# A change to a kernel

A Trainium2 kernel in Tile. Each change is traced through the code before it is run; then its result is given, and at the end why.

## The kernel

This version passes the check below.

~~~python
from contextlib import ExitStack
import concourse.bass as bass
import concourse.tile as tile
from concourse import mybir
from concourse.masks import make_identity
from concourse._compat import with_exitstack
FP = mybir.dt.float32
FR = mybir.dt.float32r
AF = mybir.ActivationFunctionType
ALU = mybir.AluOpType
AX = mybir.AxisListType
P = 128
N = 64
D = 512
K = D // P
HP = 4
TT = 4
T = TT * P
Q, B32 = 4, 32
X_PAIRS = 5
PS_MM = 5
EPS = 1e-5
class Split:
    def __init__(self, hi, lo):
        self.hi, self.lo = hi, lo
    def __getitem__(self, i):
        return Split(self.hi[i], self.lo[i])
@with_exitstack
def kernel_body(ctx: ExitStack, tc: tile.TileContext, a: dict, out: bass.AP):
    nc = tc.nc
    x_d, adj_d, adjT_d, mask_d = a["x"], a["adj"], a["adjT"], a["nodemask"]
    n_tok = x_d.shape[0]
    n_blk = n_tok // T
    const = ctx.enter_context(tc.tile_pool(name="const", bufs=1))
    wpool = ctx.enter_context(tc.tile_pool(name="weights", bufs=1))
    big = ctx.enter_context(tc.tile_pool(name="big", bufs=2))
    med = ctx.enter_context(tc.tile_pool(name="med", bufs=2))
    small = ctx.enter_context(tc.tile_pool(name="small", bufs=2))
    dram = ctx.enter_context(tc.tile_pool(name="dram", bufs=1, space=bass.MemoryType.DRAM))
    ps_mm = ctx.enter_context(tc.tile_pool(name="ps_mm", bufs=PS_MM, space=bass.MemoryType.PSUM))
    ps_sc = ctx.enter_context(tc.tile_pool(name="ps_sc", bufs=8 - PS_MM, space=bass.MemoryType.PSUM))
    def psum(name: str, shape=None):
        return ps_mm.tile(shape or [P, D], FP, tag="mm", name=name)
    def matmul3(ps, u, v, start: bool, stop: bool):
        nc.tensor.matmul(ps, u.hi, v.hi, start=start, stop=False)
        nc.tensor.matmul(ps, u.hi, v.lo, start=False, stop=False)
        nc.tensor.matmul(ps, u.lo, v.hi, start=False, stop=stop)
    def split_into(s, src):
        nc.scalar.copy(s.hi, src)
        nc.vector.tensor_tensor(s.lo, src, s.hi.bitcast(FP), ALU.subtract)
    def split_tile(pool, shape, tag: str, name: str, **kw):
        return Split(
            pool.tile(shape, FR, tag=f"{tag}h", name=f"{name}h", **kw),
            pool.tile(shape, FR, tag=f"{tag}l", name=f"{name}l", **kw),
        )
    xs = {}
    def load_x(l: int, i: int):
        x = big.tile([P, 2, D], FP, tag="x", name=f"x{l}_{i}", bufs=X_PAIRS)
        nc.sync.dma_start(x, x_pair(x_d, i) if l == 0 else xs[l, i])
        return x
    def x_pair(d, i: int):
        return d[2 * i * P : 2 * (i + 1) * P, :].rearrange("(t p) d -> p t d", p=P)
    def load_adj(l: int, b: int):
        d = adj_d if l in (0, 2) else adjT_d
        t = med.tile([P, TT, N], FP, tag="adj", name=f"adj{l}_{b}", bufs=3)
        nc.sync.dma_start(t, d[b * T : (b + 1) * T, :].rearrange("(t p) j -> p t j", p=P))
        return t
    n_raw = [0]
    def raw(name: str, k: int):
        n_raw[0] += 1
        w = wpool.tile([P, D], FP, tag="raw", name=f"raw{n_raw[0]}_{name}_{k}", bufs=3)
        nc.sync.dma_start(w, a[name][k * P : (k + 1) * P, :])
        return w
    def weight_slot(slot: int, name: str):
        return split_tile(wpool, [P, K, D], f"w{slot}", f"w_{name}")
    def weight(slot: int, name: str):
        w = weight_slot(slot, name)
        for k in range(K):
            split_into(w[:, k, :], raw(name, k))
        return w
    def column(name: str):
        c = const.tile([P, K], FP, tag=name, name=name)
        nc.sync.dma_start(c, a[name])
        return c
    def row(slot: int, name: str, src=None):
        r = const.tile([P, D], FP, tag=f"row{slot}", name=f"row_{name}")
        nc.sync.dma_start(r, (a[name] if src is None else src).to_broadcast([P, D]))
        return r
    def raw_pair(slot: int, u: str, v: str):
        w = split_tile(wpool, [P, K, D], f"w{slot}", f"raw_{u}_")
        pair = w.hi.bitcast(FP), w.lo.bitcast(FP)
        for k in range(K):
            for t, name in zip(pair, (u, v)):
                nc.sync.dma_start(t[:, k, :], a[name][k * P : (k + 1) * P, :])
        return pair
    def product_weight(slot: int, u, v, name: str):
        w = weight_slot(slot, name)
        pm = [psum(f"pw_{name}_{m}") for m in range(K)]
        for k in range(K):
            for m in range(K):
                nc.tensor.matmul(
                    pm[m], u[:, k, m * P : (m + 1) * P], v[:, k, :],
                    start=(k == 0), stop=(k == K - 1),
                )
        for m in range(K):
            split_into(w[:, m, :], pm[m])
        return w
    def spread(c, name: str):
        s = med.tile([P, K, P], FP, tag="h", name=f"spread_{name}")
        nc.vector.tensor_copy(s, c.unsqueeze(2).to_broadcast([P, K, P]))
        return s
    def rows_of(cs, w, name: str):
        ss = [spread(c, f"{name}{i}") for i, c in enumerate(cs)]
        ps = [psum(f"row_{name}{i}") for i in range(len(cs))]
        for k in range(K):
            wk = raw(w, k) if isinstance(w, str) else w[:, k, :]
            for s, p in zip(ss, ps):
                nc.tensor.matmul(p, s[:, k, :], wk, start=(k == 0), stop=(k == K - 1))
        return ps
    ident = const.tile([P, P], FP, tag="ident", name="ident")
    make_identity(nc, ident)
    ones_bd = const.tile([P, P], FP, tag="ones_bd", name="ones_bd")
    nc.gpsimd.memset(ones_bd, 0.0)
    for g in range(2):
        h = slice(g * N, (g + 1) * N)
        nc.vector.memset(ones_bd[h, h], 1.0)
    neghalf = const.tile([P, 2], FP, tag="neghalf", name="neghalf")
    nc.gpsimd.memset(neghalf, -0.5)
    bds = []
    for i in range(1):
        s = split_tile(const, [P, TT, P], f"bd{i}", f"bd{i}")
        nc.gpsimd.memset(s.hi.bitcast(FP), 0.0)
        nc.gpsimd.memset(s.lo.bitcast(FP), 0.0)
        bds.append(s)
    pbds = []
    for i in range(1):
        e = const.tile([P, HP, 2, P], FP, tag=f"pbd{i}", name=f"pbd{i}")
        nc.gpsimd.memset(e, 0.0)
        pbds.append(e)
    turn = {"bd": 0, "pbd": 0}
    def next_of(kind: str, buffers):
        turn[kind] += 1
        return buffers[turn[kind] % len(buffers)]
    dot_rows, add_rows = {}, {}
    class Block:
        pass
    dots = {}
    hqs = {}
    def normalise(l: int, i: int, x):
        n = f"{l}_{i}"
        stats = small.tile([P, 2, 6], FP, tag="stats", name=f"stats_{n}", bufs=2)
        mv = small.tile([P, 2, 2], FP, tag="mv", name=f"mv_{n}", bufs=2)
        for t in range(2):
            nc.vector.bn_stats(stats[:, t, :], x[:, t, :])
            nc.vector.bn_aggr(mv[:, t, :], stats[:, t, :])
        ve = small.tile([P, 2], FP, tag="ve", name=f"ve_{n}", bufs=2)
        nc.vector.tensor_scalar(ve, mv[:, :, 1], EPS, None, ALU.add)
        rstd = small.tile([P, 2], FP, tag="rstd", name=f"rstd_{n}", bufs=2)
        nc.gpsimd.tensor_tensor(rstd, ve, neghalf, ALU.pow)
        nmr = small.tile([P, 2], FP, tag="nmr", name=f"nmr_{n}", bufs=2)
        nc.vector.scalar_tensor_tensor(nmr, mv[:, :, 0], -1.0, rstd, ALU.mult, ALU.mult)
        if i == 0 and l in dot_rows:
            dots[l] = const.tile([P, 2, n_tok // P], FP, tag="dots", name=f"dots{l}")
        hq = med.tile([P, 2, D], FP, tag="hq", name=f"hq_{n}", bufs=2)
        for t in range(2):
            h = med.tile([P, D], FP, tag="h", name=f"h_{n}_{t}", bufs=2)
            nc.scalar.activation(
                h, x[:, t, :], AF.Relu, bias=nmr[:, t : t + 1], scale=rstd[:, t : t + 1]
            )
            for j, r in enumerate(dot_rows.get(l, ())):
                nc.vector.tensor_tensor_reduce(
                    hq[:, t, :], h, r, 1.0, 0.0, ALU.mult, ALU.add,
                    accum_out=dots[l][:, j, 2 * i + t : 2 * i + t + 1],
                )
            nc.vector.transpose(
                hq[:, t, :].rearrange("p (r k c) -> p r k c", r=Q, k=K),
                h.rearrange("p (k r f) -> p r k f", k=K, r=Q),
            )
        b, j = i // 2, i % 2
        if j == 0:
            hqs[l, b] = dram.tile(
                [TT, Q, B32, Q, D // Q], FP, tag=f"hq{l}_{b}", name=f"hq{l}_{b}"
            )
        nc.sync.dma_start(
            hqs[l, b][2 * j : 2 * j + 2].rearrange("t q f r c -> (q f) t (r c)"), hq
        )
    def tile_of(x, t: int):
        return x[t // 2][:, t % 2, :]
    finished = []
    def finish(l: int, b: int, t: int, x):
        if l == 3:
            nc.sync.dma_start(out[(b * TT + t) * P : (b * TT + t + 1) * P, :], tile_of(x, t))
        elif t % 2:
            finished.append((l, (b * TT + t) // 2, x[t // 2]))
    def flush():
        while finished:
            prepare_next(*finished.pop(0))
    def prepare_next(l: int, i: int, x):
        normalise(l + 1, i, x)
        if l + 1 in add_rows:
            r = add_rows[l + 1].unsqueeze(1).to_broadcast([P, 2, D])
            nc.gpsimd.tensor_tensor(x, x, r, ALU.add)
        xs[l + 1, i] = dram.tile([P, 2, D], FP, tag=f"xs{l + 1}_{i}", name=f"xs{l + 1}_{i}")
        nc.sync.dma_start(xs[l + 1, i], x)
    def load_block(l: int, b: int, queue=nc.scalar):
        s = Block()
        n = f"{l}_{b}"
        s.l, s.b, s.n = l, b, n
        hf = big.tile([P, K * T], FP, tag="hTf", name=f"hTf_{n}", bufs=2)
        hf4 = hf.rearrange("p (a c) -> p a c", a=TT * Q)
        for r in range(Q):
            queue.dma_start(
                hf4[r * B32 : (r + 1) * B32],
                hqs[l, b][:, :, :, r, :].rearrange("t q f c -> f (t q) c"),
            )
        s.hTf = hf.rearrange("p (t q k c) -> p t q k c", t=TT, q=Q, k=K)
        return s
    def load_rest(s, x=None):
        l, b = s.l, s.b
        s.adj = load_adj(l, b)
        if l == 0:
            mrow = med.tile([P, TT, N], FP, tag="mrow", name=f"mrow_{b}", bufs=1)
            m = mask_d[2 * TT * b : 2 * TT * (b + 1), :].rearrange("(t g) j -> g t j", g=2)
            for g in range(2):
                nc.sync.dma_start(
                    mrow[g * N : (g + 1) * N], m[g : g + 1].to_broadcast([N, TT, N])
                )
            nc.vector.tensor_tensor(s.adj, s.adj, mrow, ALU.mult)
        s.x = x or [load_x(l, 2 * b + j) for j in range(2)]
    def split_block(s):
        hT = s.hT = split_tile(big, [P, K, T], "hT", f"hT_{s.n}")
        for t in range(TT):
            src = s.hTf[:, t].rearrange("p q k c -> p k q c")
            c = slice(t * P, (t + 1) * P)
            hi, lo = (
                y[:, :, c].rearrange("p k (q c) -> p k q c", q=Q) for y in (hT.hi, hT.lo)
            )
            split_into(Split(hi, lo), src)
    def feature_major(tag: str, name: str):
        y = big.tile([P, K * T], FP, tag=tag, name=f"{tag}_{name}", bufs=1)
        return y.rearrange("p (k t) -> p k t", k=K)
    def project_m(hT, w, m: int, name: str):
        pm = psum(f"pm_{name}_{m}")
        for k in range(K):
            matmul3(pm, w[:, k, m * P : (m + 1) * P], hT[:, k, :], k == 0, k == K - 1)
        return pm
    def project_T(y, hT, w, bias, m: int, name: str):
        pm = project_m(hT, w, m, name)
        if bias is None:
            nc.scalar.copy(y[:, m, :], pm)
        else:
            nc.scalar.activation(y[:, m, :], pm, AF.Identity, bias=bias[:, m : m + 1])
    def project(hT, w, t: int, name: str, stop: bool = True):
        pm = psum(f"pm_{name}_{t}")
        for k in range(K):
            matmul3(pm, hT[:, k, t * P : (t + 1) * P], w[:, k, :], k == 0, stop and k == K - 1)
        return pm
    def products(uT, vT, name: str):
        ps = ps_sc.tile([P, TT, N], FP, tag="sc", name=f"sc_{name}")
        for t in range(TT):
            for k in range(K):
                for g in range(2):
                    c = slice(t * P + g * N, t * P + (g + 1) * N)
                    nc.tensor.matmul(
                        ps[g * N : (g + 1) * N, t, :].rearrange("p (q c) -> p q c", c=B32),
                        uT[:, k, c], vT[:, t, 2 * g : 2 * g + 2, k, :],
                        start=(k == 0), stop=(k == K - 1),
                    )
        return ps
    def normalised_bd(e, eps: float, name: str):
        den = ps_sc.tile([P, TT * N], FP, tag="sc", name=f"den_{name}")
        nc.tensor.matmul(den, ones_bd, e.rearrange("p t i -> p (t i)"), start=True, stop=True)
        r = small.tile([P, TT, N], FP, tag="r", name=f"r_{name}", bufs=2)
        rf = r.rearrange("p t i -> p (t i)")
        if eps:
            nc.vector.tensor_scalar(rf, den, eps, None, ALU.add)
            nc.vector.reciprocal(rf, rf)
        else:
            nc.vector.reciprocal(rf, den)
        nc.vector.tensor_tensor(r, e, r, ALU.mult)
        bd = next_of("bd", bds)
        for g in range(2):
            h = slice(g * N, (g + 1) * N)
            split_into(bd[h, :, h], r[h])
        return bd
    LATE = 9
    def layer0(s, w, hook, fill):
        b, x, hT = s.b, s.x, s.hT
        hook(0)
        uT = feature_major("uT", s.n)
        for m in range(K):
            project_T(uT, hT, w["m"], None, m, f"u_{s.n}")
        sc = products(uT, s.hTf, s.n)
        hook(1)
        sa = small.tile([P, TT, N], FP, tag="e", name=f"sa_{b}")
        nc.vector.tensor_tensor(sa, sc, s.adj, ALU.mult)
        wt = small.tile([P, TT], FP, tag="w", name=f"w_{b}")
        nc.vector.tensor_reduce(wt, sa, AX.X, ALU.add)
        nc.vector.tensor_tensor(wt, wt, mcol[:, b * TT : (b + 1) * TT], ALU.mult)
        pv = [project(hT, w["v"], t, f"v0_{b}") for t in (0, 1)]
        wT = ps_sc.tile([TT, 2, N], FP, tag="sc", name=f"wT_{b}")
        nc.tensor.transpose(wT.rearrange("t g i -> t (g i)"), wt, ident)
        mx = small.tile([TT, 2], FP, tag="mx0", name=f"mx0_{b}")
        nc.vector.tensor_reduce(mx, wT, AX.X, ALU.max)
        ex = small.tile([TT, 2, N], FP, tag="ex", name=f"ex_{b}", bufs=1)
        nc.vector.tensor_tensor(ex, wT, mx.unsqueeze(2).to_broadcast([TT, 2, N]), ALU.subtract)
        nc.scalar.activation(ex, ex, AF.Exp)
        tot = small.tile([TT, 2], FP, tag="tot", name=f"tot_{b}")
        nc.vector.tensor_reduce(tot, ex, AX.X, ALU.add)
        nc.vector.reciprocal(tot, tot)
        nc.vector.tensor_tensor(ex, ex, tot.unsqueeze(2).to_broadcast([TT, 2, N]), ALU.mult)
        pv += [project(hT, w["v"], t, f"v0_{b}") for t in (2, 3)]
        pa = ps_sc.tile([P, TT], FP, tag="sc", name=f"pa_{b}")
        nc.tensor.transpose(pa, ex.rearrange("t g i -> t (g i)"), ident[:TT, :TT])
        att = small.tile([P, TT], FP, tag="att", name=f"att_{b}")
        nc.vector.tensor_copy(att, pa)
        for t in range(TT):
            nc.vector.scalar_tensor_tensor(
                tile_of(x, t), pv[t], att[:, t : t + 1], tile_of(x, t), ALU.mult, ALU.add
            )
        hook(LATE)
        for t in range(TT):
            finish(0, b, t, x)
        return []
    def layer1(s, w, hook, fill):
        b, x, hT = s.b, s.x, s.hT
        hook(0)
        uT = feature_major("uT", s.n)
        for m in range(K):
            project_T(uT, hT, w["m"], w["mb"], m, f"u_{s.n}")
            fill()
        sc = products(uT, s.hTf, s.n)
        hook(1)
        e = small.tile([P, TT, N], FP, tag="e", name=f"e1_{b}")
        cj = small.tile([P, TT], FP, tag="w", name=f"cj_{b}")
        nc.vector.tensor_scalar(cj, dots[1][:, 0, b * TT : (b + 1) * TT], w["c"], None, ALU.add)
        nc.vector.tensor_tensor(e, sc, cj.unsqueeze(2).to_broadcast([P, TT, N]), ALU.add)
        nc.scalar.activation(e, e, AF.Exp)
        nc.vector.tensor_tensor(e, e, s.adj, ALU.mult)
        vs = {}
        def values(t: int):
            v = vs[t] = split_tile(med, [P, D], "v", f"v1_{b}_{t}", bufs=4)
            split_into(v, project(hT, w["v"], t, f"v1_{b}"))
        def output(t: int):
            po = psum(f"po1_{b}_{t}")
            matmul3(po, bd[:, t, :], vs[t], True, True)
            nc.vector.tensor_tensor(tile_of(x, t), po, tile_of(x, t), ALU.add)
            finish(1, b, t, x)
        values(0)
        values(1)
        bd = normalised_bd(e, 0.0, f"1_{b}")
        values(2)
        values(3)
        hook(2)
        hook(LATE)
        output(0)
        output(1)
        return [lambda: output(2), lambda: output(3)]
    def layer2(s, w, hook, fill):
        b, x, hT = s.b, s.x, s.hT
        hook(0)
        qT = feature_major("uT", s.n)
        es = med.tile([P, TT, HP, 2, N], FP, tag="e2", name=f"e2_{b}", bufs=1)
        vs = []
        def q(c: int):
            project_T(qT, hT, w["q"], b2q, c, f"q_{s.n}")
        def k(c: int):
            pm = project_m(hT, w["k"], c, f"k_{s.n}")
            for par in range(2):
                h = slice(par * N, (par + 1) * N)
                nc.scalar.activation(
                    kbds[c % 2][h, :, :, h], pm[h].rearrange("p (t g j) -> p t g j", t=TT, g=2),
                    AF.Identity, bias=b2k[h, c : c + 1],
                )
        def scores(c: int):
            ss = ps_sc.tile([P, TT, 2, N], FP, tag="sc", name=f"s2_{b}_{c}")
            for t in range(TT):
                for g in range(2):
                    nc.tensor.matmul(
                        ss[g * N : (g + 1) * N, t].rearrange("p q j -> p (q j)"),
                        qT[:, c, t * P + g * N : t * P + (g + 1) * N], kbds[c % 2][:, t, g, :],
                        start=True, stop=True,
                    )
            e = es[:, :, c]
            nc.vector.tensor_tensor(
                e, ss, s.adj.unsqueeze(2).to_broadcast([P, TT, 2, N]), ALU.mult
            )
            mx = small.tile([P, TT, 2], FP, tag="mx2", name=f"mx2_{b}_{c}", bufs=2)
            nc.vector.tensor_reduce(mx, e, AX.X, ALU.max)
            nc.vector.tensor_tensor(
                e, e, mx.unsqueeze(3).to_broadcast([P, TT, 2, N]), ALU.subtract
            )
            nc.scalar.activation(e, e, AF.Exp, scale=0.25)
            r = small.tile([P, TT, 2], FP, tag="r2", name=f"r2_{b}_{c}", bufs=2)
            nc.vector.tensor_reduce(r, e, AX.X, ALU.add)
            nc.vector.reciprocal(r, r)
            nc.vector.tensor_tensor(e, e, r.unsqueeze(3).to_broadcast([P, TT, 2, N]), ALU.mult)
        def values(t: int):
            pv = project(hT, w["v"], t, f"v2_{b}")
            v = med.tile([P, D], FR, tag="vh", name=f"v2_{b}_{t}", bufs=4).bitcast(FP)
            nc.scalar.copy(v, pv)
            vs.append(v)
        pqs, pbs = {}, {}
        def transposed(t: int):
            pq = med.tile([P, D], FR, tag="vl", name=f"pq_{b}_{t}", bufs=4).bitcast(FP)
            pq = pq.rearrange("p (h m i) -> p h m i", h=2, i=B32)
            nc.vector.transpose(pq, es[:, t].rearrange("p c q (h k) -> p h (c q) k", h=2))
            pqs[t] = pq
        def moved(t: int):
            pq = pqs[t]
            pb = pbs[t] = next_of("pbd", pbds)
            pbv = pb.rearrange("p c q (g h i) -> p g h (c q) i", g=2, h=2)
            for g in range(2):
                for kh in range(2):
                    for qh in range(2):
                        src, dst = (g * N + h * B32 for h in (qh, kh))
                        nc.vector.tensor_copy(
                            pbv[dst : dst + B32, g, qh], pq[src : src + B32, kh]
                        )
        cT = {}
        def context(t: int):
            pc = psum(f"pc_{b}_{t}", [P, HP, P])
            for c in range(HP):
                for par in range(2):
                    f = (2 * c + par) * N
                    nc.tensor.matmul(
                        pc[par * N : (par + 1) * N, c, :],
                        vs[t][:, f : f + N], pbs[t][:, c, par, :],
                        start=True, stop=True,
                    )
            cT[t] = split_tile(med, [P, K, P], "v", f"cT_{b}_{t}", bufs=4)
            split_into(cT[t], pc)
        def output(t: int):
            po = psum(f"o2_{b}_{t}")
            for k in range(K):
                matmul3(po, cT[t][:, k, :], w["o"][:, k, :], k == 0, k == K - 1)
            nc.vector.tensor_tensor(tile_of(x, t), po, tile_of(x, t), ALU.add)
            finish(2, b, t, x)
        def part1():
            context(1)
            moved(2)
            transposed(3)
            output(0)
        def part2():
            context(2)
            moved(3)
            output(1)
        def part3():
            context(3)
            output(2)
        q(0)
        fill()
        k(0)
        fill()
        q(1)
        fill()
        scores(0)
        k(1)
        fill()
        q(2)
        scores(1)
        hook(1)
        k(2)
        q(3)
        scores(2)
        k(3)
        values(0)
        scores(3)
        hook(2)
        values(1)
        values(2)
        transposed(0)
        moved(0)
        transposed(1)
        values(3)
        hook(3)
        hook(LATE)
        context(0)
        moved(1)
        transposed(2)
        return [part1, part2, part3, lambda: output(3)]
    def layer3(s, w, hook, fill):
        b, x, hT = s.b, s.x, s.hT
        y = {}
        def step(i: int, t: int, bd):
            pm = project(hT, w[i], t, f"y{i}_{b}", stop=(i == 2))
            if i < 2:
                matmul3(pm, bd[:, t, :], y[t], False, True)
            if i:
                y[t] = split_tile(med, [P, D], "v", f"y{i}_{b}_{t}", bufs=4)
                split_into(y[t], pm)
            else:
                o = med.tile([P, D], FP, tag="h", name=f"o3_{b}_{t}")
                nc.vector.tensor_tensor(o, pm, w["bs"], ALU.add)
                nc.vector.scalar_tensor_tensor(
                    tile_of(x, t), o, 0.0, tile_of(x, t), ALU.max, ALU.add
                )
                finish(3, b, t, x)
        pi = ps_sc.tile([P, TT, P], FP, tag="sc", name=f"pi_{b}")
        for t in range(TT):
            nc.tensor.transpose(
                pi[:, t, :], dots[3][:, 1, b * TT + t : b * TT + t + 1].to_broadcast([P, P]), ident
            )
        sj = small.tile([P, TT], FP, tag="w", name=f"sj_{b}")
        nc.vector.tensor_scalar(sj, dots[3][:, 0, b * TT : (b + 1) * TT], w["c"], None, ALU.add)
        z = small.tile([P, TT, N], FP, tag="e", name=f"z_{b}")
        for g in range(2):
            h = slice(g * N, (g + 1) * N)
            nc.vector.tensor_tensor(
                z[h], pi[h, :, h], sj[h].unsqueeze(2).to_broadcast([N, TT, N]), ALU.add
            )
        e = small.tile([P, TT, N], FP, tag="e", name=f"e3_{b}")
        nc.vector.scalar_tensor_tensor(e, z, 0.2, z, ALU.mult, ALU.max)
        nc.scalar.activation(e, e, AF.Exp)
        nc.vector.tensor_tensor(e, e, s.adj, ALU.mult)
        if b == 0:
            for i in range(TT):
                fill()
        step(2, 0, None)
        fill()
        step(2, 1, None)
        fill()
        hook(0)
        bd = normalised_bd(e, 1e-12, f"3_{b}")
        step(2, 2, None)
        step(2, 3, None)
        hook(LATE)
        step(1, 0, bd)
        step(1, 1, bd)
        step(0, 0, bd)
        step(1, 2, bd)
        step(0, 1, bd)
        step(1, 3, bd)
        return [lambda: step(0, 2, bd), lambda: step(0, 3, bd)]
    first = {}
    w1 = {}
    def weights1_raw():
        w1["k"], w1["q"] = raw_pair(3, "L1_Wk", "L1_Wq")
    def weights1_rows():
        bq = w1["bq"] = column("L1_bq")
        r1 = const.tile([P, D], FP, tag="row0", name="r1")
        nc.vector.tensor_copy(r1, rows_of([bq], w1["k"], "r1")[0])
        dot_rows[1] = [r1]
        add_rows[1] = row(1, "L1_bv")
    def weights1():
        bq, bk, wq = w1["bq"], column("L1_bk"), w1["q"]
        w1["m"] = product_weight(2, w1["k"], wq, "m1")
        pb = ps_sc.tile([P, K], FP, tag="sc", name="pmb")
        for m in range(K):
            for k in range(K):
                nc.tensor.matmul(
                    pb[:, m : m + 1], wq[:, k, m * P : (m + 1) * P], bk[:, k : k + 1],
                    start=(k == 0), stop=(k == K - 1),
                )
        mb = w1["mb"] = const.tile([P, K], FP, tag="mb", name="mb")
        nc.vector.tensor_copy(mb, pb)
        s = spread(bq, "bq")
        pc = ps_sc.tile([P, 1], FP, tag="sc", name="pc1")
        for k in range(K):
            nc.tensor.matmul(pc, s[:, k, :], bk[:, k : k + 1], start=(k == 0), stop=(k == K - 1))
        c = w1["c"] = const.tile([P, 1], FP, tag="c1", name="c1")
        nc.vector.tensor_copy(c, pc)
        w1["v"] = weight(3, "L1_Wv")
    w2 = {}
    kbds = []
    def zero_kbds():
        z = big.tile([P, K * T], FP, tag="hTf", name="kbds", bufs=2)
        nc.gpsimd.memset(z, 0.0)
        kbds.extend(z.rearrange("p (i t g j) -> i p t g j", i=2, t=TT, g=2))
    def weights2_qk():
        w2["q"], w2["k"] = weight(0, "L2_Wq"), weight(1, "L2_Wk")
    def weights2_add():
        r = row(2, "L2_bo")
        nc.vector.tensor_tensor(r, rows_of([column("L2_bv")], "L2_Wo", "bo")[0], r, ALU.add)
        add_rows[2] = r
    w3 = {}
    def weights3_rows():
        aw = const.tile([P, 2, K], FP, tag="aw", name="aw")
        nc.sync.dma_start(aw, a["L3_aw"])
        bv = column("L3_bv")
        ab = const.tile([P, 1], FP, tag="ab", name="ab")
        nc.sync.dma_start(ab, a["L3_ab"].to_broadcast([P, 1]))
        dot_rows[3] = []
        for i, pu in enumerate(rows_of([aw[:, 0, :], aw[:, 1, :]], "L3_WvT", "u")):
            u = const.tile([P, D], FP, tag=f"row{i}", name=f"u{i}")
            nc.vector.tensor_copy(u, pu)
            dot_rows[3].append(u)
        s = spread(bv, "bv3")
        pc = ps_sc.tile([P, 2], FP, tag="sc", name="pc3")
        for k in range(K):
            nc.tensor.matmul(pc, s[:, k, :], aw[:, :, k], start=(k == 0), stop=(k == K - 1))
        cc = const.tile([P, 2], FP, tag="cc", name="cc")
        nc.vector.tensor_copy(cc, pc)
        c = w3["c"] = const.tile([P, 1], FP, tag="c3", name="c3")
        nc.vector.tensor_tensor(c, cc[:, 0:1], cc[:, 1:2], ALU.add)
        nc.vector.tensor_tensor(c, c, ab, ALU.add)
        bs = w3["bs"] = row(2, "L3_bk", a["L3_bk"][0:1, :])
        for i in range(1, 3):
            bi = med.tile([P, D], FP, tag="h", name=f"bk{i}")
            nc.sync.dma_start(bi, a["L3_bk"][i : i + 1, :].to_broadcast([P, D]))
            nc.gpsimd.tensor_tensor(bs, bs, bi, ALU.add)
    def normalise_input(b: int):
        x = med.tile([P, TT, D], FP, tag="e2", name=f"xi_{b}", bufs=1)
        for j in range(2):
            nc.sync.dma_start(x[:, 2 * j : 2 * j + 2, :], x_pair(x_d, 2 * b + j))
        for j in range(2):
            normalise(0, 2 * b + j, x[:, 2 * j : 2 * j + 2, :])
    x0 = [load_x(0, j) for j in range(2)]
    raw0 = raw_pair(2, "L0_WqT", "L0_WkT")
    for j in range(2):
        normalise(0, j, x0[j])
    s = load_block(0, 0, nc.sync)
    split_block(s)
    w0 = {"m": product_weight(0, *raw0, "m0")}
    load_rest(s, x0)
    w0["v"] = weight(1, "L0_Wv")
    mcol = const.tile([P, n_tok // P], FP, tag="mcol", name="mcol")
    nc.sync.dma_start(mcol, a["maskcol"])
    nc.vector.tensor_scalar(mcol, mcol, float(D) ** -0.5, None, ALU.mult)
    normalise_input(1)
    b2q, b2k = column("L2_bq"), column("L2_bk")
    layers = (layer0, layer1, layer2, layer3)
    w = (w0, w1, w2, w3)
    def put(d, key, slot, name):
        def f():
            d[key] = weight(slot, name)
        return f
    last = n_blk - 1
    hooks = {
        (0, 0, 1): [weights1_raw],
        (0, 1, 1): [weights1_rows, weights1],
        (0, last - 1, 1): [weights2_add],
        (1, 1, 1): [weights2_qk],
        (2, 1, 1): [weights3_rows],
        (1, last, 1): [put(w2, "v", 2, "L2_Wv")],
        (2, 0, 0): [zero_kbds],
        (1, last, 2): [put(w2, "o", 3, "L2_Wo")],
        (2, last, 2): [put(w3, 2, 0, "L3_Wk2"), put(w3, 1, 1, "L3_Wk1")],
        (2, last, 3): [put(w3, 0, 2, "L3_Wk0")],
    }
    left = []
    def fill():
        if left:
            left.pop(0)()
    for l in range(4):
        for b in range(n_blk):
            nxt = []
            def hook(i: int):
                for f in hooks.get((l, b, i), ()):
                    f()
                if (l, b) == (3, last):
                    return
                if i == 0:
                    nl, nb = (l, b + 1) if b < last else (l + 1, 0)
                    nxt.append(load_block(nl, nb, nc.sync if (nl, nb) == (0, 1) else nc.scalar))
                    load_rest(nxt[0])
                elif i == LATE:
                    split_block(nxt[0])
                    if l == 0 and b + 2 < n_blk:
                        normalise_input(b + 2)
                    flush()
            rest = layers[l](s, w[l], hook, fill)
            assert not left
            left.extend(rest)
            s = nxt[0] if nxt else None
    while left:
        fill()
def _laid_out(i):
    def column(b):
        return b.reshape(K, P).T
    x = i["x"]
    g, n, d = x.shape
    return {
        "x": x.reshape(g * n, d),
        "adj": i["adj"].reshape(g * n, n),
        "adjT": i["adj"].transpose(0, 2, 1).reshape(g * n, n),
        "nodemask": i["nodemask"],
        "maskcol": i["nodemask"].reshape(g * n // P, P).T,
        "L0_WqT": i["L0_gnn_Wqk"][:, :D].T,
        "L0_WkT": i["L0_gnn_Wqk"][:, D:].T,
        "L0_Wv": i["L0_gnn_Wv"],
        "L1_Wq": i["L1_gnn_Wq_w"],
        "L1_Wk": i["L1_gnn_Wk_w"],
        "L1_Wv": i["L1_gnn_Wv_w"].T,
        "L1_bq": column(i["L1_gnn_Wq_b"]),
        "L1_bk": column(i["L1_gnn_Wk_b"]),
        "L1_bv": i["L1_gnn_Wv_b"].reshape(1, D),
        "L2_Wq": i["L2_gnn_Wq"].T,
        "L2_Wk": i["L2_gnn_Wk"].T,
        "L2_Wv": i["L2_gnn_Wv"].T,
        "L2_Wo": i["L2_gnn_Wo"].T,
        "L2_bq": column(i["L2_gnn_bq"]),
        "L2_bk": column(i["L2_gnn_bk"]),
        "L2_bv": column(i["L2_gnn_bv"]),
        "L2_bo": i["L2_gnn_bo"].reshape(1, D),
        "L3_WvT": i["L3_gnn_Wv"].T,
        "L3_bv": column(i["L3_gnn_bv"]),
        "L3_aw": i["L3_gnn_aw"].reshape(2, K, P).transpose(2, 0, 1),
        "L3_ab": i["L3_gnn_ab"].reshape(1, 1),
        "L3_Wk0": i["L3_gnn_Wk"][0],
        "L3_Wk1": i["L3_gnn_Wk"][1],
        "L3_Wk2": i["L3_gnn_Wk"][2],
        "L3_bk": i["L3_gnn_bk"],
    }
def kernel(**inputs):
    import numpy as _np
    import concourse.bacc as _bacc
    import concourse.tile as _tile
    from concourse import mybir as _mybir
    from concourse.bass_utils import run_bass_kernel_spmd as _run
    nc = _bacc.Bacc("TRN2", target_bir_lowering=False, num_devices=1)
    arrays, args = {}, {}
    for name, v in _laid_out({k: _np.asarray(v) for k, v in inputs.items()}).items():
        v = _np.ascontiguousarray(v)
        arrays[f"in_{name}_dram"] = v
        args[name] = nc.dram_tensor(
            f"in_{name}_dram", v.shape, _mybir.dt.from_np(v.dtype), kind="ExternalInput"
        ).ap()
    shape = inputs["x"].shape
    out = nc.dram_tensor("out_0_dram", (shape[0] * shape[1], shape[2]), FP, kind="ExternalOutput").ap()
    with _tile.TileContext(nc) as tc:
        kernel_body(tc, args, out)
    r = _run(nc, [arrays], core_ids=[0])
    return r.results[0]["out_0_dram"].reshape(shape)
~~~

## The check

Each version is built for the chip and then run in the instruction-level simulator with its race detector on. The run must end, and the outputs must be finite and agree with the reference within bounds. A version can fail by a data race, a semaphore race, a deadlock, NaN or inf, wrong values, a read of memory that it has not written, or a refusal by the build. The simulator fills memory that was never written with NaN and refuses most reads of bytes that still belong to an earlier tile. Tile gives a tile its slot at its first write; tiles of one tag take their slots in the order in which the code first writes them, while other ready work may be reordered; a deadlock over slots is found when the kernel is built.

## Change 1, to the kernel above

~~~diff
--- before.py
+++ after.py
@@ -55,7 +55,10 @@
         )
     xs = {}
     def load_x(l: int, i: int):
-        x = big.tile([P, 2, D], FP, tag="x", name=f"x{l}_{i}", bufs=X_PAIRS)
+        if l == 0 and i % (X_PAIRS + 2) >= X_PAIRS:
+            x = med.tile([P, 2, D], FP, tag="e2", name=f"x{l}_{i}", bufs=2)
+        else:
+            x = big.tile([P, 2, D], FP, tag="x", name=f"x{l}_{i}", bufs=X_PAIRS)
         nc.sync.dma_start(x, x_pair(x_d, i) if l == 0 else xs[l, i])
         return x
     def x_pair(d, i: int):
@@ -215,7 +218,7 @@
             )
         s.hTf = hf.rearrange("p (t q k c) -> p t q k c", t=TT, q=Q, k=K)
         return s
-    def load_rest(s, x=None):
+    def load_rest(s):
         l, b = s.l, s.b
         s.adj = load_adj(l, b)
         if l == 0:
@@ -226,7 +229,7 @@
                     mrow[g * N : (g + 1) * N], m[g : g + 1].to_broadcast([N, TT, N])
                 )
             nc.vector.tensor_tensor(s.adj, s.adj, mrow, ALU.mult)
-        s.x = x or [load_x(l, 2 * b + j) for j in range(2)]
+        s.x = inputs.pop(b) if l == 0 else [load_x(l, 2 * b + j) for j in range(2)]
     def split_block(s):
         hT = s.hT = split_tile(big, [P, K, T], "hT", f"hT_{s.n}")
         for t in range(TT):
@@ -360,7 +363,9 @@
         b, x, hT = s.b, s.x, s.hT
         hook(0)
         qT = feature_major("uT", s.n)
-        es = med.tile([P, TT, HP, 2, N], FP, tag="e2", name=f"e2_{b}", bufs=1)
+        es = [
+            med.tile([P, TT, 2, 2, N], FP, tag="e2", name=f"e2_{b}_{i}", bufs=2) for i in range(2)
+        ]
         vs = []
         def q(c: int):
             project_T(qT, hT, w["q"], b2q, c, f"q_{s.n}")
@@ -381,7 +386,7 @@
                         qT[:, c, t * P + g * N : t * P + (g + 1) * N], kbds[c % 2][:, t, g, :],
                         start=True, stop=True,
                     )
-            e = es[:, :, c]
+            e = es[c // 2][:, :, c % 2]
             nc.vector.tensor_tensor(
                 e, ss, s.adj.unsqueeze(2).to_broadcast([P, TT, 2, N]), ALU.mult
             )
@@ -404,7 +409,11 @@
         def transposed(t: int):
             pq = med.tile([P, D], FR, tag="vl", name=f"pq_{b}_{t}", bufs=4).bitcast(FP)
             pq = pq.rearrange("p (h m i) -> p h m i", h=2, i=B32)
-            nc.vector.transpose(pq, es[:, t].rearrange("p c q (h k) -> p h (c q) k", h=2))
+            for i in range(2):
+                nc.vector.transpose(
+                    pq[:, :, 4 * i : 4 * i + 4],
+                    es[i][:, t].rearrange("p c q (h k) -> p h (c q) k", h=2),
+                )
             pqs[t] = pq
         def moved(t: int):
             pq = pqs[t]
@@ -599,20 +608,19 @@
             bi = med.tile([P, D], FP, tag="h", name=f"bk{i}")
             nc.sync.dma_start(bi, a["L3_bk"][i : i + 1, :].to_broadcast([P, D]))
             nc.gpsimd.tensor_tensor(bs, bs, bi, ALU.add)
+    inputs = {}
     def normalise_input(b: int):
-        x = med.tile([P, TT, D], FP, tag="e2", name=f"xi_{b}", bufs=1)
+        if b not in inputs:
+            inputs[b] = [load_x(0, 2 * b + j) for j in range(2)]
         for j in range(2):
-            nc.sync.dma_start(x[:, 2 * j : 2 * j + 2, :], x_pair(x_d, 2 * b + j))
-        for j in range(2):
-            normalise(0, 2 * b + j, x[:, 2 * j : 2 * j + 2, :])
-    x0 = [load_x(0, j) for j in range(2)]
+            normalise(0, 2 * b + j, inputs[b][j])
+    inputs[0] = [load_x(0, j) for j in range(2)]
     raw0 = raw_pair(2, "L0_WqT", "L0_WkT")
-    for j in range(2):
-        normalise(0, j, x0[j])
+    normalise_input(0)
     s = load_block(0, 0, nc.sync)
     split_block(s)
     w0 = {"m": product_weight(0, *raw0, "m0")}
-    load_rest(s, x0)
+    load_rest(s)
     w0["v"] = weight(1, "L0_Wv")
     mcol = const.tile([P, n_tok // P], FP, tag="mcol", name="mcol")
     nc.sync.dma_start(mcol, a["maskcol"])
~~~

### Trace

1. The diff, hunk by hunk.
- `load_x`: at layer 0 pairs with `i % 7 >= 5` go to tag "e2" of `med` (2 slots); the rest stay on "x" (5 slots).
- `load_rest`: the parameter `x` goes; at layer 0 `s.x` is `inputs.pop(b)`.
- layer2 `es`: one "e2" tile [P,4,4,2,64] becomes two of [P,4,2,2,64], with bufs=2.
- `scores`: index `es[c // 2][:, :, c % 2]`.
- `transposed`: one transpose becomes two, each writing four of the eight 32-column groups in each half (`h`) of `pq`.
- `normalise_input`: loads its pairs by `load_x`, keeps them in `inputs`, and normalises from them; the separate "e2" staging tile goes.
- Prologue: `inputs[0]`, `normalise_input(0)`, `load_rest(s)`.

2. Space. The old "e2" tile was 4·512·4 = 8 KiB, one slot. The new tiles are 2·512·4 = 4 KiB for an input pair and 4·2·2·64·4 = 4 KiB for half of `es`, two slots. The total is 8 KiB both ways.

3. Layer 2 indexing. For c = 0..3, `es[c // 2][:, :, c % 2]` gives (0,0), (0,1), (1,0), (1,1), each [P,4,2,64] like the old `es[:, :, c]`. In `transposed`, the old group order was (c q), m = 2c + q, 0..7. With half i, c' and q give m = 4i + 2c' + q, so `pq[:, :, 4 * i : 4 * i + 4]` receives exactly c = 2i and 2i+1. Source and destination are both [P,2,4,32]. The 32×32 blocks remain whole. Both halves are SBUF fp32 on VectorE, as before. Closed.

4. Names. `inputs` is a local of `kernel_body` set before the prologue uses it; `load_rest` and `normalise_input` close over it. Block 0 is popped by the prologue, block 1 is entered by `normalise_input(1)` and popped at block 0's `hook(0)`. Block b+2 is entered at block b's `LATE` and popped at block b+1's `hook(0)`. Every key exists before its pop. `load_rest` for (1, 0) has l = 1 and uses `load_x`. Closed.

5. How many blocks exist? The input shape is not printed. The `hooks` dictionary settles a lower bound: with `last = 1`, `(0, last - 1, 1)` equals `(0, 0, 1)` and would drop `weights1_raw`; with `last = 2` it equals `(0, 1, 1)` and would drop `weights1`, leaving `w["m"]` of layer 1 undefined. The starting version passes, so n_blk is at least 4, and pairs 0 to 7 at least exist.

6. Layer 0 slots by hand, in code order.
- Prologue: pairs 0, 1 take "x" slots 1, 2. `normalise_input(1)` takes pairs 2, 3: slots 3, 4.
- Block 0 `hook(0)`: pops `inputs[1]`, no loads. `hook(LATE)`: `normalise_input(2)` loads pair 4 (4 % 7 = 4, "x" slot 5) and pair 5 (5 % 7 = 5, "e2" slot 1). Then `flush()` finds an empty list. After `LATE`, `finish(0, 0, t, x)` appends pairs 0 and 1.
- Block 1 `hook(LATE)`: the closure runs `split_block(nxt[0])`, then `normalise_input(3)`, then `flush()`. Pair 6 (6 % 7 = 6) takes "e2" slot 2. Pair 7 (7 % 7 = 0) is the sixth tile of tag "x".

So pair 7 needs a slot when pairs 0, 1, 2, 3, 4 hold all five.

7. Which of these can be released without what follows? Pair 0 and pair 1 are last read in `prepare_next`, reached by the `flush()` of block 1, after `normalise_input(3)` in the code. Pairs 2 and 3 are finished after block 1's `LATE` and flushed in block 2. Pair 4 belongs to block 2. So the first slot to free waits on `prepare_next(0, 0, x)`, which begins with `normalise(1, 0, x)`, and ends with `nc.sync.dma_start(xs[l + 1, i], x)`.

8. Can the scheduler simply run that flush first while the load of pair 7 waits? Other ready work may be reordered, so a late flush alone would not be fatal. The question is whether `normalise(1, 0, x)` is ready without pair 7. Its first instruction is `nc.vector.bn_stats(stats[:, t, :], x[:, t, :])`, the first write of `stats_1_0`, of tag "stats". The tag's tiles are first written in code order: `stats_0_6`, `stats_0_7`, `stats_1_0`. `stats_0_7` is first written by `bn_stats` reading pair 7.

9. The circle, then:
- the DMA into pair 7 needs an "x" slot, first freed by pair 0 or pair 1;
- pair 0 is freed after `normalise(1, 0, x)`, whose `bn_stats` writes `stats_1_0`; pair 1 needs `stats_1_1`, later still;
- `stats_1_0` comes after the first write of `stats_0_7`;
- `stats_0_7` reads pair 7, which has not been loaded.

The tags "mv", "ve", "rstd", "nmr", "hq" and "h" repeat the same order, so the cycle does not rest on one tag.

10. Was this cycle in the starting version? There `normalise_input` loaded its own "e2" tile, freed by its own normalisation, and did not touch tag "x". The layer 0 `load_x` calls were in `load_rest`, and a late pair there delayed only the final residual add of its block. The staging copy that kept normalisation off the "x" slots is what the change removes. At the `LATE` of block 1 eight pairs are live: 0 to 7, against 5 + 2 = 7 slots. The count of step 6 gives the same shortage.

11. Remaining place: "e2" hand-over to layer 2. Pairs 5 and 6 are released by their flushes, and later layer 0 pairs or the `es` halves follow. This adds no earlier fault. No unordered access was seen: the semaphores over these tiles are Tile's.

12. Weighing. The layer 2 split and the renamed inputs hold. The slot cycle at pair 7 does not depend on timing: the trip is reached for every n_blk of 4 or more, and no other "x" tile can free first. It should be met at the build, as a deadlock over slots, before any value is computed.

Verdict before the run: it deadlocks (chance of passing: 4 in 100).

### Result

The version deadlocked.

~~~text
DeadlockException: Deadlock detected!
Tile x0_7_793 (needed by I-794, InstDMACopy from kernel.py::62) is waiting for a slot of tag 'x' of pool 'big' (bufs=5); all of that tag's slots are held by x0_0_95, x0_1_97, x0_2_222, x0_3_224, x0_4_468.
Tile x0_12_1641 (needed by I-1642, InstDMACopy from kernel.py::62) is waiting for a slot of tag 'e2' of pool 'med' (bufs=2); all of that tag's slots are held by x0_5_470, x0_6_791.
Tile row_L3_bk_9671 (needed by I-9672, InstDMACopy from kernel.py::90) is waiting for a slot of tag 'row2' of pool 'const' (bufs=1); all of that tag's slots are held by row_L2_bo_4385.
Tile raw12_L2_Wo_3_4401 (needed by I-4402, InstDMACopy from kernel.py::75) is waiting for a slot of tag 'raw' of pool 'weights' (bufs=3); all of that tag's slots are held by raw10_L2_Wo_1_4395, raw11_L2_Wo_2_4398, raw9_L2_Wo_0_4392.
Tile adj0_6_1742 (needed by I-1743, InstDMACopy from kernel.py::69) is waiting for a slot of tag 'adj' of pool 'med' (bufs=3); all of that tag's slots are held by adj0_3_893, adj0_4_1176, adj0_5_1459.
Tile mrow_7_2027 (needed by I-2028, InstDMACopy from kernel.py::228) is waiting for a slot of tag 'mrow' of pool 'med' (bufs=1); all of that tag's slots are held by mrow_6_1744.
If the tiles on a line above must be live at the same time, raise bufs= for their tag or give some of them another tag.
  line 729, in kernel: with _tile.TileContext(nc) as tc:
~~~

## Trying a fix

Steps 6 to 9 found this fault. The message's first line confirms them: x0_7_793 waits for tag 'x' (bufs=5), held by pairs 0, 1, 2, 3 and 4. The flush that would free pairs 0 and 1 must therefore precede `normalise_input(b + 2)` in code order.

~~~diff
--- before.py
+++ after.py
@@ -665,7 +665,7 @@
                 elif i == LATE:
                     split_block(nxt[0])
+                    flush()
                     if l == 0 and b + 2 < n_blk:
                         normalise_input(b + 2)
-                    flush()
             rest = layers[l](s, w[l], hook, fill)
             assert not left
~~~

After the flush at block b only pairs 2b to 2b + 5 are live, six against seven slots. Pair i reuses the slot of pair i - 7, at most pair 2b - 2, already flushed. `dot_rows[1]` is set at block 1's `hook(1)`, before its flush. Space is unchanged. The risk is a hidden fault at the layer 1 or layer 2 hand-over, or in the split transpose; both look sound, so passing is likely. Chance of passing: 88 in 100.

The patched version passed the check.

The run confirms that moving `flush()` ahead clears the deadlock and that nothing behind it fails; the patched version was not run on a chip. The patch cures the fault for the check. It keeps the whole change and gives up only the lead of `normalise_input(b + 2)` over the flush in their shared tags. The cause's "must therefore precede" is too strong: an eighth slot would also break this wait.

## Why change 1 failed

The case turns on the rule that tiles of one tag are first written in code order. It applies here because `normalise_input(b + 2)` and `flush()` both call `normalise` and share its tags, so a flush that stands later in the code cannot run ahead to free a slot. In the starting kernel the separate "e2" tile, freed by its own normalisation, protected the same order of calls.

On a chip. The build stops while the instructions are being ordered, so no program exists and nothing reaches a chip.

The trace in hindsight. Steps 6 to 9 decided it: the count placed the shortage at pair 7, named pairs 0 to 4 as the holders, and found why the late flush cannot run ahead. One remark in step 10 is not exact: it puts the starting version's layer 0 `load_x` calls in `load_rest`, but block 0's two calls stood in the prologue, as `x0`. The finding does not rest on it. Step 5's bound of four blocks holds; `mrow_7_2027` shows at least eight. The closing of the circle in steps 8 and 9 rests on the order of first writes, which the message does not print. The patched version keeps the split `es`, the `inputs` dictionary and the 5 + 2 slots, so its pass also bears out the closures in steps 3 and 4.

To carry over. When a change keeps a staged tile alive for later use, count the live tiles at the next load, and check whether the code that frees the oldest one comes after that load and shares ordered tags with the work that needs it.
